# A change to a kernel

A Trainium2 kernel in raw Bass. Each change is traced through the code before it is run; then its result is given, and at the end why.

## The inputs

From the reference program:

~~~python
kernel_name = 'mk_prb_d1_jaxref_r4_a6d52a'
~~~

The reference program's inputs, by name, type and shape:

~~~text
L0_attn_x: float32 [1, 4096, 256]
L0_attn_Wq: float32 [256, 256]
L0_attn_bq: float32 [256]
L0_attn_Wk: float32 [256, 256]
L0_attn_bk: float32 [256]
L0_attn_Wv: float32 [256, 256]
L0_attn_bv: float32 [256]
L0_attn_Wo: float32 [256, 256]
L0_attn_bo: float32 [256]
L0_attn_gamma: float32 [256]
L0_attn_beta: float32 [256]
L0_attn_W1: float32 [256, 1024]
L0_attn_b1: float32 [1024]
L0_attn_W2: float32 [1024, 256]
L0_attn_b2: float32 [256]
L0_ffn_gate_w: float32 [8, 256]
L0_ffn_gate_b: float32 [8]
L0_ffn_up_w: float32 [8, 816, 256]
L0_ffn_up_b: float32 [8, 816]
L0_ffn_gp_w: float32 [8, 816, 256]
L0_ffn_gp_b: float32 [8, 816]
L0_ffn_down_w: float32 [8, 256, 816]
L0_ffn_down_b: float32 [8, 256]
~~~

## The kernel

This version passes the check below. Parts that the changes do not touch are left out, as marked.

~~~python
import concourse.bass as bass
from concourse import mybir
from collections import namedtuple
from contextlib import ExitStack
import numpy as np
F32, F32R = mybir.dt.float32, mybir.dt.float32r
I32, U32 = mybir.dt.int32, mybir.dt.uint32
ALU, ACT, AX = mybir.AluOpType, mybir.ActivationFunctionType, mybir.AxisListType
ds = bass.ds
P = 128
S, D, H, DH, WIN = 4096, 256, 8, 32, 64
KC = D // P
F1 = 4 * D
FC1 = F1 // P
E, F = 8, 816
NT = S // P
GT = 4
YB = 4
XB = 4
FILLS = 6
GN = GT * P
NG = S // GN
# ... lines 23 to 28 stand in the diff
REC = D + 2
# ... lines 30 to 36 left out
DV = 4
GA = 3
BIW = 2 * FCH
# ... lines 40 to 42 left out
C_ID, C_TRI, C_ONE, C_REV, C_TOK, C_BLK = 0, P, 2 * P, 3 * P, 3 * P + E, 3 * P + E + NT
C_EPS = C_BLK + NB
C_HOT = C_EPS + 1
C_W = C_HOT + 1
C_MID, C_LAST, C_FIRST = C_W, C_W + 2 * P, C_W + 4 * P
C_ALL = C_W + 6 * P
def constants():
# ... lines 50 to 60 left out
    c[:, C_BLK:C_BLK + NB] = BT * np.arange(NB)[None, :]
    c[:, C_EPS] = EPS
# ... lines 63 to 72 stand in the diff
HI = ("X",)
assert all(len(uses) % 2 == 0 for uses in SEGMENTS.values())
Turn = namedtuple("Turn", "seg g f")
LEADING, OPENING, CLOSING, TRAILING = Turn("lead", 0, 0), Turn("first", 0, 0), Turn("last", NG - 1, NG - 2), Turn("tail", NG, NG - 1)
# ... lines 77 to 85 left out
def m_use(name, turn):
    n = SEGMENTS[turn.seg].index(name)
    return n % 2, uses_before(turn, lambda uses: len(uses) // 2) + n // 2
def hi_use(name, turn):
    def rounded(uses):
        return sum(u.startswith(HI) for u in uses)
    uses = SEGMENTS[turn.seg]
    return uses_before(turn, rounded) + rounded(uses[:uses.index(name)])
# ... lines 94 to 104 stand in the diff
        def sems(names):
            return [ctx.enter_context(nc.semaphore(n)) for n in names.split()]
        def phase():
            stack = ExitStack()
            def tile(name, shape, dtype=F32):
                return stack.enter_context(nc.sbuf_tensor(name, [P, *shape] if isinstance(shape, list) else shape, dtype))
            return stack, tile
        bank = [ctx.enter_context(nc.psum_tensor(f"bank{i}", [P, 512], F32)) for i in range(8)]
# ... lines 113 to 115 left out
        cst = tile("cst", [C_W])
        ident, eps = cst[:, C_ID:C_ID + P], cst[:, C_EPS:C_EPS + 1]
        xn = tile("xn", [NT, D])
# ... lines 119 to 125 stand in the diff
        w1_s = tile("w1_s", [2, KC, F1], F32R)
# ... lines 127 to 131 left out
        gb_b = tile("gb_b", [E])
        col = tile("col", [3 * KC + FC1])
# ... lines 134 to 137 left out
        zrec = tile("zrec", [REC])
        q = tile("q", [KC, GN])
        nbq = tile("nbq", [KC])
        v = tile("v", [WT, H, DH])
        sm = tile("sm", [2, H, 2 * P])
# ... lines 143 to 156 stand in the diff
        r8i = [tile(f"r8i_{n}", [E], I32) for n in range(2)]
        rb, fold = tile("rb", [NB, E]), tile("fold", [NT, E])
# ... lines 159 to 177 left out
        bias = tile("bias", [2, BIW])
# ... lines 179 to 191 left out
        const_loaded, small_loaded, zrec_ready, xs_filled, pads_filled = sems("const_loaded small_loaded zrec_ready xs_filled pads_filled")
# ... lines 193 to 209 stand in the diff
        gelu_hi, gelu_split = sems("gelu_hi gelu_split")
        gu_loaded, dw_loaded, bi_loaded, xr_loaded = (sems(f"{n}_0 {n}_1") for n in ("gu_loaded", "dw_loaded", "bi_loaded", "xr_loaded"))
        gu_hi, gu_hi_act, gu_split, dw_hi, dw_split, dw_split_pool = sems("gu_hi gu_hi_act gu_split dw_hi dw_split dw_split_pool")
        ct_full, ct_hi, ct_split = sems("ct_full ct_hi ct_split")
        gu_full, gs_ready, z_ready, hf_ready, hhi_ready, h_split, pad_high = sems("gu_full gs_ready z_ready hf_ready hhi_ready h_split pad_high")
        y_full, y_ready, y_kept = sems("y_full y_ready y_kept")
# ... lines 216 to 221 left out
        passed = dict(zip((mybir.EngineType.SP, mybir.EngineType.Pool, mybir.EngineType.DVE), sems("passed_sp passed_pool passed_dve")))
        def one(ap):
            return ap.rearrange("p o d -> p (o d)")
        def spread(ap, shape):
            return ap.rearrange("p (n o) -> p n o", o=1).to_broadcast(shape)
# ... lines 227 to 236 stand in the diff
            eng.wait_ge(m_free[b], n + 1)
            for k in range(2):
                eng.wait_ge(scattered[k], 16 * NT)
# ... lines 240 to 244 left out
        def settle(eng):
            eng.sem_inc(passed[eng.engine])
# ... lines 247 to 264 left out
        def _(sp):
            for g in range(XB):
# ... lines 267 to 273 stand in the diff
            for n in range(4):
# ... lines 275 to 289 stand in the diff
                sp.dma_start(xs_dram.rearrange("(n p) c -> p n c", p=P)[:, rows_at:rows_at + SLOTS // P // FILLS, :],
# ... lines 291 to 316 stand in the diff
                sp.dma_start(dst, records[ds(e, 1)].rearrange("o p w -> p (o w)"), cond=new).then_inc(loaded, 16)
# ... lines 318 to 329 left out
            def load_dw(b, p, wait=True):
# ... lines 331 to 338 left out
                for at, of, cs in ((slice(0, P), slice(0, P), whole), (slice(0, WIN), slice(0, WIN), tail), (slice(WIN, P), slice(0, WIN), tail)):
                    sp.dma_start(raw_dw[at, p, cs], dw_rec[ds(e, 1), of, cs].rearrange("o p w -> p (o w)"), cond=new).then_inc(dw_loaded[p], 16)
            def load_bias(b, p, wait=True):
                if wait:
                    sp.wait_ge(z_ready, (b - 1) * FCH)
# ... lines 344 to 364 stand in the diff
            sp.wait_ge(slots_ready, 1)
# ... lines 366 to 369 left out
            sp.wait_ge(m_full[b], n + 1)
# ... lines 371 to 408 left out
            sp.wait_ge(out_stored, 16 * NG)
        @block.gpsimd
        def _(pool):
            def load_dense(n):
                src, _, chunks, width = DENSE[n]
                if n >= 2:
# ... lines 415 to 427 stand in the diff
                nc.gpsimd.tensor_copy(hi, w).then_inc(wraw_hi, 1)
                pool.wait_ge(wraw_hi, n + 1)
                nc.gpsimd.tensor_tensor(lo, w, hi.bitcast(F32), ALU.subtract).then_inc(wraw_split, 1)
# ... lines 431 to 434 left out
                pool.wait_ge(slot_step, done[0])
# ... lines 436 to 441 stand in the diff
            for n in range(5):
                dst, ahead = other[n % 2], 1 << n
                follow(nc.gpsimd.tensor_tensor(dst[:, ahead:NT, :], src[:, ahead:NT, :], src[:, 0:NT - ahead, :], ALU.add))
                follow(nc.gpsimd.tensor_copy(dst[:, 0:ahead, :], src[:, 0:ahead, :]))
# ... lines 446 to 453 stand in the diff
                follow(nc.gpsimd.tensor_tensor(fold[:, :, :], rt[11][:, :, :], sel[:, :, :], ALU.mult))
# ... lines 455 to 458 left out
            def scatter(g):
                for j in range(GT):
                    t = g * GT + j
                    for k in range(2):
                        nc.gpsimd.tensor_copy(stage[:, k, 0:D], one(xn[:, ds(t, 1), :])).then_inc(staged, 1)
                        nc.gpsimd.tensor_copy(stage[:, k, D:REC], one(meta[:, k, ds(t, 1), :])).then_inc(staged, 1)
                        nc.gpsimd.tensor_copy(sidx[:, k:k + 1], slot[:, k, ds(t, 1)]).then_inc(staged, 1)
                        pool.wait_ge(staged, t * 6 + (3 * k + 3))
                        settle(pool)
                        nc.gpsimd.indirect_dma_start(xs_dram, bass.IndirectOffsetOnAxis(sidx[:, k:k + 1], 0), stage[:, k, :], None).then_inc(scattered[k], 16)
                    for k in range(2):
                        pool.wait_ge(scattered[k], t * 16 + 16)
                    settle(pool)
            def residual(g):
                pool.wait_ge(xres_loaded, g * 16 + 16)
                for j in range(GT):
                    pool.wait_ge(x2_ready, g * GT + (j + 1))
                    nc.gpsimd.tensor_tensor(xres[:, j, :], xres[:, j, :], x2[:, j, :], ALU.add).then_inc(x2_half, 1)
                    pool.wait_ge(x2_half, g * GT + (j + 1))
                    nc.gpsimd.tensor_tensor(xres[:, j, :], xres[:, j, :], b2_b, ALU.add).then_inc(x2_summed, 1)
# ... lines 479 to 490 stand in the diff
            def keep_meta(b, p):
# ... lines 492 to 498 left out
            def dw_low(b, p, c):
                cs = slice(c * D, (c + 1) * D)
# ... lines 501 to 529 left out
            blocks_of(pool, body)
# ... lines 531 to 562 stand in the diff
                nc.scalar.activation(q[:, c, :], bk[:, :], ACT.Identity, bias=nbq[:, c:c + 1], scale=-SCALE).then_inc(m_free[b], 1)
            def v_copy(at, j):
# ... lines 565 to 570 stand in the diff
                for c in range(KC):
# ... lines 572 to 586 left out
            def gelu(at):
                for c in range(FC1):
# ... lines 589 to 591 left out
                        act.wait_ge(gelu_split, at.g * FC1 + (c - 1))
# ... lines 593 to 603 stand in the diff
            for j in range(WT):
# ... lines 605 to 607 left out
            def turn(at):
                g, more = at.g, at.seg != "last"
                for j in range(GT):
# ... lines 611 to 625 left out
                        probs(at, j + 1, 2)
# ... lines 627 to 647 stand in the diff
                x2_hi(at)
# ... lines 649 to 680 left out
            def body(b, p):
                act.wait_ge(bi_loaded[p], through(b, p, 16))
                more = not isinstance(b, int) or b < NB - 1
# ... lines 684 to 698 left out
            blocks_of(act, body)
# ... lines 700 to 727 stand in the diff
                ins.then_inc(route, 1)
                dve.wait_ge(route, steps[0])
# ... lines 730 to 738 stand in the diff
                link(nc.vector.tensor_tensor(scratch[:, :, :], scratch[:, :, :], rev, ALU.mult))
# ... lines 740 to 743 left out
            def route_second():
                link(nc.vector.scalar_tensor_tensor(rt[3][:, :, :], one1[:, :, :], -3e38, logits[:, :, :], ALU.mult, ALU.add))
                pick(rt[3], r1[2], one2, rt[4], r1[3])
                link(nc.vector.tensor_tensor(rt[7][:, :, :], logits[:, :, :], spread(r1[0][:, :], big), ALU.subtract))
                link(nc.vector.tensor_tensor(r1[5][:, :], r1[2][:, :], r1[0][:, :], ALU.subtract))
                assert steps[0] == ROUTE_EXP
                link(nc.vector.tensor_tensor(rt[9][:, :, :], one1[:, :, :], one2[:, :, :], ALU.add))
                assert steps[0] == ROUTE_PICKS
            def route_weights():
# ... lines 753 to 757 left out
                link(nc.vector.tensor_copy(meta[:, 0, :, 1], r1[9][:, :]))
                link(nc.vector.tensor_tensor(meta[:, 1, :, 1], r1[9][:, :], r1[6][:, :], ALU.mult))
# ... lines 760 to 771 stand in the diff
                link(nc.vector.tensor_scalar(r8i[1][:, :], r8i[0][:, :], BT.bit_length() - 1, None, ALU.logical_shift_right))
                link(nc.vector.tensor_scalar(r8[0][:, :], r8i[1][:, :], float(BT), None, ALU.mult))
                src = r8[0]
                for n in range(3):
                    dst, ahead = r8[1 + n], 1 << n
                    link(nc.vector.tensor_tensor(dst[:, ahead:E], src[:, ahead:E], src[:, 0:E - ahead], ALU.add))
                    link(nc.vector.tensor_copy(dst[:, 0:ahead], src[:, 0:ahead]))
                    src = dst
                nc.vector.tensor_tensor(r8[4][:, :], r8[3][:, :], r8[0][:, :], ALU.subtract).then_inc(starts_ready, 1)
# ... lines 781 to 789 left out
            def full(name, at):
                b, n = m_use(name, at)
                dve.wait_ge(m_full[b], n + 1)
# ... lines 793 to 807 stand in the diff
                b, n = m_use("BO", at)
                dve.wait_ge(free, n + 1)
                dve.sem_inc(bo_ready, 1)
# ... lines 811 to 828 left out
            def normalise(at, j):
                n = at.g * GT + j
                bk, free = full(f"O{j}", at)
# ... lines 832 to 837 left out
            def attention_stats(at, j):
                n = at.g * GT + (j + 1)
                b, use = m_use(f"A{j}", at)
# ... lines 841 to 854 left out
            def x2_lo(at, n):
                bk, free = full(f"X{n}", at)
                cs = slice(n * BT, (n + 1) * BT)
# ... lines 858 to 861 left out
            def dense_sum(at, j):
# ... lines 863 to 865 left out
                dve.wait_ge(x2_summed, at.f * GT + (j + 1))
# ... lines 867 to 879 stand in the diff
                    ahead = more or j < GT - 1
# ... lines 881 to 889 left out
# ... lines 890 to 921 stand in the diff
# ... lines 922 to 1012 left out
        def _(pe):
            def passes(dst, lhs, rhs, start, stop):
# ... lines 1015 to 1043 stand in the diff
                    bo, no = m_use(other, at)
                    if bo != b:
                        pe.wait_ge(m_free[bo], no + 1)
                if not isinstance(n, int) or n > 0:
                    pe.wait_ge(m_free[b], n)
                return m_bank[b], m_full[b]
            every = slice(None)
            def parts(w, k, cs):
# ... lines 1052 to 1074 stand in the diff
                for k in range(KC):
                    ins = passes(bk[:, 0:D], pair(xw_h, xw_l, every, k, slice(j * P, (j + 1) * P)), parts(wv_s, k, every), k == 0, k == KC - 1)
                ins.then_inc(full, 1)
# ... lines 1078 to 1125 left out
            def widen(at):
                bk, full = take("F0", at)
                for n in range(2):
                    b, k = m_use(f"X{n}", at)
                    pe.wait_ge(m_free[b], k + 1)
                    cs = slice(n * BT, (n + 1) * BT)
# ... lines 1132 to 1134 left out
                for c in range(1, FC1):
                    bk, full = take(f"F{c}", at)
# ... lines 1137 to 1139 left out
            def narrow(at, j, chunks):
                for c in chunks:
                    if c == 0:
                        bk, full = take(f"Y{j}", at)
                    else:
                        b, _ = m_use(f"Y{j}", at)
                        bk, full = m_bank[b], m_full[b]
                    if j == 0:
                        pe.wait_ge(gelu_split, at.f * FC1 + (c + 1))
                    ins = passes(bk[:, 0:D], pair(h_h, h_l, every, c, slice(j * P, (j + 1) * P)), parts(w2_s, c, every), c == 0, c == FC1 - 1)
# ... lines 1150 to 1160 stand in the diff
                    bv = col[:, 2 * KC + FC1 + k:2 * KC + FC1 + k + 1].to_broadcast([P, P])
# ... lines 1162 to 1174 stand in the diff
                b, use = m_use(f"K{n}", LEADING)
                pe.wait_ge(m_free[b], use + 1)
            scores(LEADING, GT)
# ... lines 1178 to 1183 stand in the diff
            def turn(at):
                g, more = at.g, at.seg != "last"
                def fill(j, *chunks):
                    if at.seg != "first":
                        narrow(at, j, chunks)
# ... lines 1189 to 1193 left out
                def half_slot(j):
                    turn_probs(at, j, 2)
# ... lines 1196 to 1238 stand in the diff
                    values(at, 2)
# ... lines 1240 to 1313 left out
    gate = a["L0_ffn_gate_w"].T.reshape(KC, P, E).transpose(1, 0, 2)
# ... lines 1315 to 1332 left out
    for n, (name, last) in enumerate((("gp_b", 0), ("up_b", WIN))):
# ... lines 1334 to 1348 left out
~~~

## The check

Each version is built for the chip and then run in the instruction-level simulator with its race detector on. The run must end, and the outputs must be finite and agree with the reference within bounds. A version can fail by a data race, a semaphore race, a deadlock, NaN or inf, wrong values, a read of memory that it has not written, or a refusal by the build. The simulator fills memory that was never written with NaN and refuses most reads of bytes that still belong to an earlier tile. The race detector takes semaphore waits and drains, with what follows from them, as order. Queue order serves between TensorE's matmuls and transposes, except in the row-tile case below; on another engine it does not order a compute instruction's write after an earlier compute instruction's read, whatever the distance. It also counts as data races, when nothing orders them, two engines on one PSUM bank and 32-partition quadrant, reads included; two matmuls from different row tiles of one tiling mode into one bank and quadrant; and two Pool instructions in which different Q7 cores both read or both write the same 16 partitions, the cores being counted from each operand's start partition. A wait on an engine's compute instruction covers its earlier compute instructions. Most reads of SBUF or PSUM bytes last written under another tensor's name are refused, padding included.

## Change 1, to the kernel above

~~~diff
--- before.py
+++ after.py
@@ -23,6 +23,8 @@
 WT = GT + 1
 WN = WT * P
 PADROWS = S + 2 * WIN
+GH = NG // 2
+LW = 32
 BT = 2 * P
 NB = (2 * S - E) // BT + E
 SLOTS = NB * BT
@@ -63,10 +65,10 @@
     c[FR, C_HOT] = 1
     return c
 V = [f"V{j}" for j in range(WT)]
-LEAD = ["XT0", "XT1", "XT2", "Q0", "Q1", "K0", "K1", "K2", "K3"] + V
-TURN = (["Y0", "Y1", "O0", "XT0", "XT1", "A0", "Y2", "O1", "XT2", "A1", "Q0", "Q1", "K0", "K1", "O2", "K2", "K3", "V0", "V1",
+LEAD = ["Q0", "Q1", "K0", "K1", "K2", "K3"] + V + ["BO"]
+TURN = (["Y0", "Y1", "O0", "A0", "Y2", "O1", "A1", "Q0", "Q1", "K0", "O2", "K1", "V1",
          "A2", "V2", "O3", "V3", "A3", "V4", "Y3", "X0", "X1"] + [f"F{c}" for c in range(FC1)])
-FIRST = ["C", "BO"] + [u for u in TURN if u[0] != "Y"]
+FIRST = ["O0", "A0", "C0", "C1"] + [u for u in TURN if u[0] != "Y" and u not in ("O0", "A0")]
 LAST = [u for u in TURN if u not in LEAD]
 TAIL = [f"Y{j}" for j in range(GT)]
 SEGMENTS = dict(lead=LEAD, first=FIRST, mid=TURN, last=LAST, tail=TAIL)
@@ -94,11 +96,11 @@
 PAIRS = 4
 def tile_at(turn, j):
     return 0 if turn.seg == "lead" else turn.g * GT + j
-ROUTE_EXP, ROUTE_PICKS = 14, 15
+ROUTE_EXP, ROUTE_PICKS = 15, 16
 ROUTE_SLOTS = 23
 SMALL = 9
 def program(nc, x, wq, wk, wv, wo, w1, w2, gate, rows, cols, gu_rec, dw_rec, bi_rec, const, out):
-    xn_dram = nc.dram_tensor("xn_dram", (PADROWS, D), F32, kind="Internal").ap()
+    xt_dram = nc.dram_tensor("xt_dram", (KC, P, PADROWS), F32, kind="Internal").ap().rearrange("k p s -> p k s")
     xs_dram = nc.dram_tensor("xs_dram", (SLOTS, REC), F32, kind="Internal").ap()
     y_dram = nc.dram_tensor("y_dram", (2 * S, D), F32, kind="Internal").ap()
     with ExitStack() as ctx:
@@ -119,7 +121,7 @@
         blk_e = tile("blk_e", (1, 2 * NB), I32)
         dense, tile = phase()
         wq_s, wk_s, wv_s = (tile(n, [2, KC, D], F32R) for n in ("wq_s", "wk_s", "wv_s"))
-        xwin = tile("xwin", [WT, D])
+        xwin = tile("xwin", [KC, WN])
         xw_h, xw_l = (tile(n, [KC, WN], F32R) for n in ("xw_h", "xw_l"))
         k = tile("k", [KC, WN])
         wo_s = tile("wo_s", [KC, D])
@@ -143,14 +145,15 @@
         wide_share = tile("wide_share", [2, D])
         least, total, share = (tile(n, [2, KC, PAIRS]) for n in ("least", "total", "share"))
         first, tile = phase()
-        gate_s = tile("gate_s", [KC, E])
+        gate_s = tile("gate_s", [KC, LW])
         wraw = tile("wraw", [2, KC * F1])
         xg = tile("xg", [XB, GT, D])
-        xt = tile("xt", [2, KC, GN])
+        xt = tile("xt", [GH, KC, GN])
+        lt = tile("lt", [2, GN])
         st6 = tile("st6", [2, GT, 6])
         mv = tile("mv", [2, GT, 2])
         sd = tile("sd", [2, GT])
-        rstd = tile("rstd", [2, GT])
+        rstd, shift = tile("rstd", [2, GT]), tile("shift", [2, GT])
         rt = [tile(f"rt{n}", [NT, E]) for n in range(12)]
         r1 = [tile(f"r1_{n}", [NT]) for n in range(10)]
         r8 = [tile(f"r8_{n}", [E]) for n in range(6)]
@@ -193,17 +196,18 @@
         wraw_loaded = sems("wraw_loaded_0 wraw_loaded_1")
         wraw_hi, wraw_split = sems("wraw_hi wraw_split")
         xg_loaded = sems("xg_loaded_0 xg_loaded_1 xg_loaded_2 xg_loaded_3")
-        xn_stored = sems("xn_stored_0 xn_stored_1")
-        stats6, stats_ready, sd_ready, rstd_ready, xn_ready, xn_kept = sems("stats6 stats_ready sd_ready rstd_ready xn_ready xn_kept")
-        xt_full, xt_copied, gate_full = sems("xt_full xt_copied gate_full")
+        xt_stored = sems("xt_stored_0 xt_stored_1 xt_stored_2 xt_stored_3")
+        stats6, stats_ready, sd_ready, rstd_ready, shift_ready, xn_ready = sems("stats6 stats_ready sd_ready rstd_ready shift_ready xn_ready")
+        xt_full, xt_copied, gate_zero, gate_full, lt_copied, logits_full = sems("xt_full xt_copied gate_zero gate_full lt_copied logits_full")
         route, route_exp, slots_ready, counts_kept, starts_ready, slot_step = sems("route route_exp slots_ready counts_kept starts_ready slot_step")
         staged, = sems("staged")
         scattered = sems("scattered_0 scattered_1")
-        win_loaded, xres_loaded = sems("win_loaded xres_loaded")
+        win_loaded, xw_hi, xw_split, xres_loaded = sems("win_loaded xw_hi xw_split xres_loaded")
         m_full, m_free = sems("m_full_0 m_full_1"), sems("m_free_0 m_free_1")
         m_hi, = sems("m_hi")
         s_full, masked = sems("s_full masked")
         t_full, t_free = sems("t_full_0 t_full_1"), sems("t_free_0 t_free_1")
+        k_kept, v_kept = sems("k_kept v_kept")
         nbq_ready, probs_ready, share_kept, share_ready = sems("nbq_ready probs_ready share_kept share_ready")
         bo_ready, xb_ready, ln6, ln_stats, ln_sd, ln_rstd, scaled, x2_ready, x2_half, x2_summed = sems(
             "bo_ready xb_ready ln6 ln_stats ln_sd ln_rstd scaled x2_ready x2_half x2_summed")
@@ -227,10 +231,10 @@
         def across(ap, shape):
             return ap.rearrange("p (o n) -> p o n", o=1).to_broadcast(shape)
         def wait_first_done(eng):
-            for stored in xn_stored:
-                eng.wait_ge(stored, 16 * NG // 2)
-            eng.wait_ge(xn_kept, NG)
-            eng.wait_ge(gate_full, NG + 2)
+            for stored in xt_stored:
+                eng.wait_ge(stored, 16 * (NG // GH))
+            eng.wait_ge(xn_ready, NT)
+            eng.wait_ge(logits_full, 2)
             eng.wait_ge(wraw_split, len(DENSE))
         def wait_dense_done(eng):
             b, n = m_use("Y3", TRAILING)
@@ -267,7 +271,8 @@
                 sp.dma_start(xg[:, g], x_g[g]).then_inc(xg_loaded[g], 16)
                 if g == 0:
                     sp.dma_start(cst[:, :], const[:, 0:C_W]).then_inc(const_loaded, 16)
-            sp.dma_start(gate_s[:, :, :], gate).then_inc(small_loaded, 16)
+            sp.wait_ge(gate_zero, 1)
+            sp.dma_start(gate_s[:, :, 0:E], gate).then_inc(small_loaded, 16)
             sp.dma_start(gb_b[:, :], rows[4:5, 0:E].to_broadcast([P, E])).then_inc(small_loaded, 16)
             sp.dma_start(col[:, :], cols).then_inc(small_loaded, 16)
             sp.dma_start(masks[:, :, :].rearrange("p n c -> p (n c)"), const[:, C_W:C_ALL]).then_inc(small_loaded, 16)
@@ -275,15 +280,13 @@
                 sp.dma_start(rowb[:, n, :], rows[n:n + 1, :].to_broadcast([P, D])).then_inc(small_loaded, 16)
             sp.dma_start(wo_s[:, :, :], wo.rearrange("(c p) n -> p c n", p=P)).then_inc(small_loaded, 16)
             sp.wait_ge(zrec_ready, 2)
-            sp.dma_start(xn_dram[0:WIN, :], zrec[0:WIN, 0:D]).then_inc(pads_filled, 16)
-            sp.dma_start(xn_dram[WIN + S:PADROWS, :], zrec[0:WIN, 0:D]).then_inc(pads_filled, 16)
-            def store_xn(g):
+            for pad in (slice(0, WIN), slice(WIN + S, PADROWS)):
+                sp.dma_start(xt_dram[:, :, pad], zrec[:, 0:KC * WIN].rearrange("p (k s) -> p k s", k=KC)).then_inc(pads_filled, 16)
+            def store_xt(g):
+                sp.wait_ge(xt_copied, g * KC + KC)
+                sp.dma_start(xt_dram[:, :, WIN + g * GN:WIN + (g + 1) * GN], xt[:, g % GH]).then_inc(xt_stored[g % GH], 16)
+            def load_again(g):
                 sp.wait_ge(xn_ready, g * GT + GT)
-                sp.dma_start(xn_dram[g * GN + WIN:(g + 1) * GN + WIN, :].rearrange("(t p) d -> p t d", p=P), xg[:, g % XB]).then_inc(xn_stored[g % 2], 16)
-            def load_again(g):
-                sp.wait_ge(xn_stored[g % 2], 16 * (g // 2 + 1))
-                sp.wait_ge(xn_kept, g + 1)
-                sp.wait_ge(xt_full, g + 1)
                 sp.dma_start(xg[:, g % XB], x_g[g + XB]).then_inc(xg_loaded[g % XB], 16)
             def fill(n):
                 rows_at = n * (SLOTS // P // FILLS)
@@ -291,26 +294,25 @@
                              across(zrec[:, :], [P, SLOTS // P // FILLS, REC])).then_inc(xs_filled, 16)
             assert SLOTS // P % FILLS == 0
             def load_group(g):
-                sp.dma_start(xwin[:, :, :], xn_dram[ds(g * GN, WN), :].rearrange("(t p) d -> p t d", p=P)).then_inc(win_loaded, 16)
+                sp.dma_start(xwin[:, :, :], xt_dram[:, :, ds(g * GN, WN)]).then_inc(win_loaded, 16)
             def load_residual(g):
                 sp.dma_start(xres[:, :, :], x_g[ds(g, 1)].rearrange("o p t d -> p (o t) d")).then_inc(xres_loaded, 16)
-            store_xn(0)
             for g in range(XB):
-                store_xn(g + 1)
                 load_again(g)
-                if g == 1:
-                    sp.wait_ge(pads_filled, 32)
-                    load_group(0)
-            for g in range(XB + 1, NG):
-                for n in range(2):
-                    fill(2 * (g - XB - 1) + n)
-                store_xn(g)
+                store_xt(g)
+            sp.wait_ge(pads_filled, 32)
+            for g in range(2):
+                sp.wait_ge(xt_stored[g], 16)
+            load_group(0)
+            for g in range(XB, NG):
+                store_xt(g)
+            sp.wait_ge(xt_stored[2], 16)
+            sp.wait_ge(xw_split, 1)
+            load_group(1)
+            for n in range(FILLS):
+                fill(n)
             wait_first_done(sp)
             load_residual(0)
-            b, n = m_use("XT2", LEADING)
-            sp.wait_ge(m_full[b], n + 1)
-            settle(sp)
-            load_group(1)
             def load_record(dst, records, b, loaded):
                 e = sp.value_load(blk_e[0:1, ds(b, 1)], min_val=0, max_val=E - 1)
                 new = sp.value_load(blk_e[0:1, ds(b + NB, 1)], min_val=0, max_val=1)
@@ -344,21 +346,17 @@
                 settle(sp)
                 load_record(bias[:, p], bi_rec, b, bi_loaded[p])
             def turn(at):
-                if at.seg != "last":
-                    b, n = m_use("XT2", at)
-                    sp.wait_ge(m_full[b], n + 1)
-                    settle(sp)
-                if at.seg == "first":
-                    load_group(2)
-                    return
                 b, n = m_use("Y3", at)
                 sp.wait_ge(m_free[b], n + 1)
                 settle(sp)
                 load_residual(at.g)
-            turn(OPENING)
+            sp.wait_ge(xw_split, 2)
+            load_group(2)
             with sp.Fori(0, NG - 3) as f:
+                sp.wait_ge(xw_split, f + 3)
+                settle(sp)
+                load_group(f + 3)
                 turn(Turn("mid", f + 1, f))
-                load_group(f + 3)
             turn(Turn("mid", NG - 2, NG - 3))
             b, n = m_use("V4", Turn("mid", NG - 2, NG - 3))
             sp.wait_ge(m_full[b], n + 1)
@@ -415,13 +413,22 @@
                     pool.wait_ge(wraw_split, n - 1)
                 pool.dma_start(wraw[:, n % 2, 0:chunks * width].rearrange("p (c n) -> p c n", c=chunks),
                                src.rearrange("(c p) n -> p c n", p=P)).then_inc(wraw_loaded[n % 2], 16)
+            nc.gpsimd.memset(gate_s[:, :, :], 0.0).then_inc(gate_zero, 1)
             load_dense(0)
             nc.gpsimd.memset(zrec[:, :], 0.0).then_inc(zrec_ready, 1)
             pool.wait_ge(zrec_ready, 1)
             nc.gpsimd.iota(zrec[:, D:D + 1].bitcast(I32), [[0, 1]], base=2 * S, channel_multiplier=1).then_inc(zrec_ready, 1)
+            def split_window(g, cs):
+                pool.wait_ge(win_loaded, g * 16 + 16)
+                settle(pool)
+                nc.gpsimd.tensor_copy(xw_h[:, :, cs], xwin[:, :, cs]).then_inc(xw_hi, 1)
+                pool.wait_ge(xw_hi, g + 1)
+                nc.gpsimd.tensor_tensor(xw_l[:, :, cs], xwin[:, :, cs], xw_h[:, :, cs].bitcast(F32), ALU.subtract).then_inc(xw_split, 1)
             for n, (_, dst, chunks, width) in enumerate(DENSE):
                 if n + 1 < len(DENSE):
                     load_dense(n + 1)
+                else:
+                    split_window(0, slice(0, WN))
                 pool.wait_ge(wraw_loaded[n % 2], 16 * (n // 2 + 1))
                 w = wraw[:, n % 2, 0:chunks * width]
                 hi, lo = (dst[:, part].rearrange("p c n -> p (c n)") for part in range(2))
@@ -436,6 +443,12 @@
             def add_bias(g):
                 for j in range(GT):
                     nc.gpsimd.tensor_tensor(xb[:, j, :], one(xn[:, ds(g * GT + j, 1), :]), bo_b, ALU.add).then_inc(xb_ready, 1)
+            b, n = m_use("V4", LEADING)
+            pool.wait_ge(m_full[b], n + 1)
+            split_window(1, slice(WIN, WN))
+            wait_first_done(pool)
+            pool.wait_ge(bo_ready, 1)
+            add_bias(0)
             big = [P, NT, E]
             pool.wait_ge(counts_kept, 1)
             src, other = rt[5], [rt[10], rt[11]]
@@ -446,8 +459,6 @@
                 src = dst
             follow(nc.gpsimd.tensor_tensor(rt[11][:, :, :], src[:, :, :], rt[5][:, :, :], ALU.subtract))
             follow(nc.gpsimd.tensor_tensor(rt[11][:, :, :], rt[11][:, :, :], rt[3][:, :, :], ALU.add))
-            pool.wait_ge(bo_ready, 1)
-            add_bias(0)
             pool.wait_ge(starts_ready, 1)
             follow(nc.gpsimd.tensor_tensor(rt[11][:, :, :], rt[11][:, :, :], across(r8[4][:, :], big), ALU.add))
             for k, sel in enumerate((rt[2], rt[6])):
@@ -479,12 +490,18 @@
             pool.wait_ge(small_loaded, 16 * SMALL)
             pool.wait_ge(xs_filled, 16 * FILLS)
             pool.wait_ge(slots_ready, 1)
-            pool.wait_ge(xn_kept, NG)
-            with pool.Fori(0, NG - 1) as g:
+            with pool.Fori(0, NG - 2) as g:
                 scatter(g)
                 residual(g)
                 settle(pool)
                 add_bias(g + 1)
+                pool.wait_ge(m_hi, g * 2 + 1)
+                settle(pool)
+                split_window(g + 2, slice(WIN, WN))
+                settle(pool)
+            scatter(NG - 2)
+            residual(NG - 2)
+            add_bias(NG - 1)
             scatter(NG - 1)
             residual(NG - 1)
             wait_dense_done(pool)
@@ -531,32 +548,40 @@
             send(NB - 1, (NB - 1) % 2)
         @block.scalar
         def _(act):
-            def sqrt_group(g, par):
+            def sqrt_group(g):
                 act.wait_ge(stats_ready, g * GT + GT)
-                nc.scalar.activation(sd[:, par], mv[:, par, :, 1], ACT.Sqrt, bias=eps).then_inc(sd_ready, 1)
-            def copy_group(g, par):
-                act.wait_ge(xn_ready, g * GT + GT)
-                nc.scalar.activation(xn[:, ds(g * GT, GT), :], xg[:, par], ACT.Copy).then_inc(xn_kept, 1)
+                nc.scalar.activation(sd[:, g % 2], mv[:, g % 2, :, 1], ACT.Sqrt, bias=eps).then_inc(sd_ready, 1)
+            def normalise_group(g):
+                act.wait_ge(shift_ready, g + 1)
+                for t in range(GT):
+                    nc.scalar.activation(xn[:, g * GT + t, :], xg[:, g % XB, t, :], ACT.Identity, bias=shift[:, g % 2, t:t + 1],
+                                         scale=rstd[:, g % 2, t:t + 1]).then_inc(xn_ready, 1)
+            def copy_group(g):
                 act.wait_ge(xt_full, g + 1)
-                act.wait_ge(gate_full, g + 1)
+                if g >= GH:
+                    act.wait_ge(gate_full, 1)
+                    act.wait_ge(xt_stored[g % GH], 16)
                 for k in range(KC):
-                    nc.scalar.activation(xt[:, par % 2, k, :], bank[2 * (par % 2) + k][:, :], ACT.Copy).then_inc(xt_copied, 1)
-            act.sem_inc(xt_copied, 4)
+                    nc.scalar.activation(xt[:, g % GH, k, :], bank[2 * (g % 2) + k][:, :], ACT.Copy).then_inc(xt_copied, 1)
+            def copy_logits(h):
+                act.wait_ge(gate_full, h + 1)
+                nc.scalar.activation(lt[:, h, :], bank[4 + h][:, :], ACT.Copy).then_inc(lt_copied, 1)
             act.wait_ge(const_loaded, 16)
-            with act.Fori(0, NG // XB) as i:
-                sqrt_group(i * XB, 0)
-                for par in range(XB):
-                    if par + 1 < XB:
-                        sqrt_group(i * XB + (par + 1), (par + 1) % 2)
-                    copy_group(i * XB + par, par)
+            sqrt_group(0)
+            for g in range(NG):
+                if g + 1 < NG:
+                    sqrt_group(g + 1)
+                normalise_group(g)
+                if g >= 1:
+                    copy_group(g - 1)
+                if g == GH + 2:
+                    copy_logits(0)
+            copy_group(NG - 1)
+            copy_logits(1)
             def full(name, at):
                 b, n = m_use(name, at)
                 act.wait_ge(m_full[b], n + 1)
                 return m_bank[b]
-            def window_hi(at, n):
-                w = BT if n < 2 else P
-                bk = full(f"XT{n}", at)
-                nc.scalar.activation(xw_h[:, :, n * BT:n * BT + w], bk[:, :].rearrange("p (k c) -> p k c", k=KC)[:, :, 0:w], ACT.Copy).then_inc(m_hi, 1)
             def q_copy(at, c):
                 b, _ = m_use(f"Q{c}", at)
                 bk = full(f"Q{c}", at)
@@ -565,6 +590,10 @@
                 b, n = m_use(f"V{j}", at)
                 bk = full(f"V{j}", at)
                 nc.scalar.activation(v[:, j, :, :], bk[:, 0:D].rearrange("p (h d) -> p h d", d=DH), ACT.Copy).then_inc(m_free[b], 1)
+            def v_front(at):
+                b, n = m_use("V1", at)
+                act.wait_ge(m_full[b], n + 1)
+                nc.scalar.activation(v[:, 0, :, :], v[:, GT, :, :], ACT.Copy).then_inc(v_kept, 1)
             def probs(at, j, r):
                 n = tile_at(at, j)
                 act.wait_ge(masked, n * H + (2 * r + 2))
@@ -593,11 +622,8 @@
                     nc.scalar.activation(h1[:, c % 2, :], bk[:, :], ACT.Gelu, bias=col[:, 4 + c:5 + c]).then_inc(m_free[b], 1)
                     act.wait_ge(m_free[b], n + 1)
                     nc.scalar.activation(h_h[:, c, :], h1[:, c % 2, :], ACT.Copy).then_inc(gelu_hi, 1)
-            act.sem_inc(t_free[1], 1)
             act.wait_ge(small_loaded, 16 * SMALL)
             nc.scalar.activation(nbq[:, :], col[:, 0:KC], ACT.Copy, scale=-SCALE).then_inc(nbq_ready, 1)
-            for n in range(3):
-                window_hi(LEADING, n)
             act.wait_ge(nbq_ready, 1)
             for c in range(KC):
                 q_copy(LEADING, c)
@@ -627,21 +653,17 @@
                     shares_copy(g, j)
                     if ahead:
                         probs(at, j + 1, 3)
-                    if more and j == 0:
-                        window_hi(at, 0)
-                        window_hi(at, 1)
-                    elif more and j == 1:
-                        window_hi(at, 2)
-                    elif more and j == 2:
-                        v_copy(at, 0)
+                    if more and j == 2:
+                        v_front(at)
                         v_copy(at, 1)
-                    elif more:
+                    elif more and j == 3:
                         v_copy(at, 3)
                     if at.seg == "first" and j == 1:
                         act.wait_ge(route, ROUTE_EXP)
                         nc.scalar.activation(rt[8][:, :, :], rt[7][:, :, :], ACT.Exp).then_inc(route_exp, 1)
                         nc.scalar.activation(r1[6][:, :], r1[5][:, :], ACT.Exp).then_inc(route_exp, 1)
                 if more:
+                    act.wait_ge(v_kept, g + 1)
                     v_copy(at, 4)
                 act.wait_ge(ln_stats, g * GT + GT)
                 nc.scalar.activation(sd2[:, :], mv2[:, :, 1], ACT.Sqrt, bias=eps).then_inc(ln_sd, 1)
@@ -700,28 +722,25 @@
         @block.vector
         def _(dve):
             dve.wait_ge(const_loaded, 16)
-            def statistics(g, i, par):
-                dve.wait_ge(xg_loaded[par], i * 16 + 16)
+            def statistics(g):
+                dve.wait_ge(xg_loaded[g % XB], g // XB * 16 + 16)
                 for t in range(GT):
-                    nc.vector.bn_stats(st6[:, par % 2, t, :], xg[:, par, t, :]).then_inc(stats6, 1)
+                    nc.vector.bn_stats(st6[:, g % 2, t, :], xg[:, g % XB, t, :]).then_inc(stats6, 1)
                 dve.wait_ge(stats6, g * GT + GT)
-                settle(dve)
                 for t in range(GT):
-                    nc.vector.bn_aggr(mv[:, par % 2, t, :], st6[:, par % 2, t, :]).then_inc(stats_ready, 1)
-            def standardise(g, par):
-                dve.wait_ge(stats_ready, g * GT + GT)
+                    nc.vector.bn_aggr(mv[:, g % 2, t, :], st6[:, g % 2, t, :]).then_inc(stats_ready, 1)
+            def shift_group(g):
                 dve.wait_ge(sd_ready, g + 1)
-                nc.vector.reciprocal(rstd[:, par % 2], sd[:, par % 2]).then_inc(rstd_ready, 1)
+                if g >= 2:
+                    dve.wait_ge(xn_ready, (g - 1) * GT)
+                nc.vector.reciprocal(rstd[:, g % 2], sd[:, g % 2]).then_inc(rstd_ready, 1)
                 dve.wait_ge(rstd_ready, g + 1)
-                for t in range(GT):
-                    nc.vector.tensor_scalar(xg[:, par, t, :], xg[:, par, t, :], mv[:, par % 2, t, 0:1], rstd[:, par % 2, t:t + 1],
-                                            ALU.subtract, ALU.mult).then_inc(xn_ready, 1)
-            with dve.Fori(0, NG // XB) as i:
-                statistics(i * XB, i, 0)
-                for par in range(XB):
-                    if par + 1 < XB:
-                        statistics(i * XB + (par + 1), i, par + 1)
-                    standardise(i * XB + par, par)
+                nc.vector.scalar_tensor_tensor(shift[:, g % 2], mv[:, g % 2, :, 0], -1.0, rstd[:, g % 2], ALU.mult, ALU.mult).then_inc(shift_ready, 1)
+            statistics(0)
+            for g in range(NG):
+                if g + 1 < NG:
+                    statistics(g + 1)
+                shift_group(g)
             steps = [0]
             def link(ins):
                 steps[0] += 1
@@ -730,9 +749,12 @@
             big = [P, NT, E]
             rev = across(cst[:, C_REV:C_REV + E], big)
             logits, one1, one2 = rt[0], rt[2], rt[6]
-            dve.wait_ge(gate_full, NG + 2)
             dve.wait_ge(small_loaded, 16 * SMALL)
-            link(nc.vector.tensor_tensor(logits[:, :, :], bank[4][:, 0:NT * E].rearrange("p (t e) -> p t e", e=E), across(gb_b[:, :], big), ALU.add))
+            for h in range(2):
+                dve.wait_ge(logits_full, h + 1)
+                link(nc.vector.tensor_tensor(logits[:, h * NT // 2:(h + 1) * NT // 2, :].rearrange("p (n t) e -> p n t e", t=GT),
+                                             bank[4 + h][:, :].rearrange("p (t n c) -> p n t c", t=GT, n=GH)[:, :, :, 0:E],
+                                             gb_b[:, :].rearrange("p (a b e) -> p a b e", a=1, b=1).to_broadcast([P, GH, GT, E]), ALU.add))
             def pick(values, top, sel, scratch, index):
                 link(nc.vector.tensor_reduce(top[:, :], values[:, :, :], AX.X, ALU.max))
                 link(nc.vector.tensor_tensor(scratch[:, :, :], values[:, :, :], spread(top[:, :], big), ALU.is_equal))
@@ -760,12 +782,12 @@
                 for k in range(2):
                     link(nc.vector.tensor_scalar(meta[:, k, :, 0].bitcast(I32), cst[:, C_TOK:C_TOK + NT], float(k * S), None, ALU.add))
             def route_starts(at):
-                bk, free = full("C", at)
                 for n, part in enumerate((rt[3], rt[5])):
-                    ins = nc.vector.tensor_copy(part[:, :, :], bk[:, n * NT * E:(n + 1) * NT * E].rearrange("p (t e) -> p t e", e=E))
-                ins.then_inc(free, 1)
-                b, n = m_use("C", at)
-                dve.wait_ge(m_free[b], n + 1)
+                    bk, free = full(f"C{n}", at)
+                    nc.vector.tensor_copy(part[:, :, :], bk[:, 0:NT * E].rearrange("p (t e) -> p t e", e=E)).then_inc(free, 1)
+                for n in range(2):
+                    b, use = m_use(f"C{n}", at)
+                    dve.wait_ge(m_free[b], use + 1)
                 dve.sem_inc(counts_kept, 1)
                 link(nc.vector.tensor_reduce(r8[5][:, :], rt[5][:, :, :].rearrange("p t e -> p e t"), AX.X, ALU.add))
                 link(nc.vector.tensor_scalar(r8i[0][:, :], r8[5][:, :], float(BT - 1), None, ALU.add))
@@ -793,15 +815,17 @@
                 if name.startswith(HI):
                     dve.wait_ge(m_hi, hi_use(name, at) + 1)
                 return m_bank[b], m_free[b]
-            def window_lo(at, n):
-                w = BT if n < 2 else P
-                bk, free = full(f"XT{n}", at)
-                cs = slice(n * BT, n * BT + w)
-                nc.vector.tensor_tensor(xw_l[:, :, cs], bk[:, :].rearrange("p (k c) -> p k c", k=KC)[:, :, 0:w], xw_h[:, :, cs].bitcast(F32), ALU.subtract).then_inc(free, 1)
-            def k_copy(at, n):
+            def k_lead(n):
                 c, half = n // 2, n % 2
-                bk, free = full(f"K{n}", at)
+                bk, free = full(f"K{n}", LEADING)
                 nc.vector.tensor_scalar(k[:, c, half * WN // 2:(half + 1) * WN // 2], bk[:, 0:WN // 2], col[:, 2 + c:3 + c], None, ALU.add).then_inc(free, 1)
+            def k_front(at):
+                full("K0", at)
+                nc.vector.tensor_copy(k[:, :, 0:P], k[:, :, GN:WN]).then_inc(k_kept, 1)
+                dve.wait_ge(k_kept, at.g + 1)
+            def k_copy(at, c):
+                bk, free = full(f"K{c}", at)
+                nc.vector.tensor_scalar(k[:, c, P:WN], bk[:, :], col[:, 2 + c:3 + c], None, ALU.add).then_inc(free, 1)
             def add_bv(at):
                 bk, free = full("BO", at)
                 nc.vector.tensor_tensor(bo_b, bk[:, 0:D], bo_b, ALU.add).then_inc(free, 1)
@@ -867,13 +891,12 @@
                 bk, free = full(f"Y{j}", at)
                 nc.vector.tensor_tensor(one(xn[:, ds(at.f * GT + j, 1), :]), bk[:, 0:D], xres[:, j, :], ALU.add).then_inc(free, 1)
             dve.sem_inc(t_free[0], 1)
-            for n in range(3):
-                window_lo(LEADING, n)
+            dve.sem_inc(t_free[1], 1)
+            for n in range(4):
+                k_lead(n)
             route_first()
-            for n in range(4):
-                k_copy(LEADING, n)
-            route_second()
             masked_min(LEADING, GT, range(PAIRS), begin)
+            add_bv(LEADING)
             def turn(at):
                 g, more = at.g, at.seg != "last"
                 for j in range(GT):
@@ -890,32 +913,27 @@
                     if ahead:
                         masked_min(at, j + 1, (1, 2, 3), mask)
                     if more and j == 2:
+                        k_front(at)
                         k_copy(at, 0)
-                        k_copy(at, 1)
                     if j:
                         attention_stats(at, j - 1)
                     if j == 0 and at.seg == "first":
                         wait_first_done(dve)
-                        route_starts(at)
-                        add_bv(at)
+                        route_second()
                     elif j == 0:
                         dense_sum(at, 0)
                         dense_sum(at, 1)
                     elif j == 1 and at.seg != "first":
                         dense_sum(at, 2)
                     normalise(at, j)
-                    if more and j == 0:
-                        window_lo(at, 0)
-                        window_lo(at, 1)
-                    elif more and j == 1:
-                        window_lo(at, 2)
-                    elif more and j == 2:
-                        k_copy(at, 2)
-                        k_copy(at, 3)
+                    if more and j == 2:
+                        k_copy(at, 1)
                     if at.seg == "first":
                         if j == 1:
+                            route_starts(at)
+                        elif j == 2:
                             route_weights()
-                        elif j == 2:
+                        elif j == 3:
                             route_blocks()
                 if at.seg != "first":
                     dve.wait_ge(x2_summed, at.f * GT + GT)
@@ -1015,29 +1033,34 @@
                 nc.tensor.matmul(dst, lhs[0], rhs[0], start=start, stop=False)
                 nc.tensor.matmul(dst, lhs[0], rhs[1], start=False, stop=False)
                 return nc.tensor.matmul(dst, lhs[1], rhs[0], start=False, stop=stop)
-            pe.sem_inc(gate_full, 2)
             pe.wait_ge(const_loaded, 16)
-            pe.wait_ge(small_loaded, 16 * SMALL)
-            def turn_group(g, par):
+            def turn_group(g):
                 pe.wait_ge(xn_ready, g * GT + GT)
-                pe.wait_ge(xt_copied, g * 2 + 2)
+                if g >= 2:
+                    pe.wait_ge(xt_copied, (g - 2) * KC + KC)
                 for k in range(KC):
                     for t in range(GT):
-                        ins = nc.tensor.transpose(bank[2 * (par % 2) + k][:, t * P:(t + 1) * P], xg[:, par, t, k * P:(k + 1) * P], ident)
+                        ins = nc.tensor.transpose(bank[2 * (g % 2) + k][:, t * P:(t + 1) * P], xn[:, g * GT + t, k * P:(k + 1) * P], ident)
                 ins.then_inc(xt_full, 1)
-            def gate_group(g, par):
-                pe.wait_ge(xt_copied, g * 2 + 6)
+            def gate_groups(h):
+                pe.wait_ge(xt_copied, (h + 1) * GH * KC)
+                for k in range(KC):
+                    for n in range(GH):
+                        ins = nc.tensor.matmul(bank[4 + h][n * LW:(n + 1) * LW, :], gate_s[:, k, :], xt[:, n, k, :], start=(k == 0), stop=(k == KC - 1))
+                ins.then_inc(gate_full, 1)
+            def turn_logits(h):
+                pe.wait_ge(lt_copied, h + 1)
                 for t in range(GT):
-                    for k in range(KC):
-                        ins = nc.tensor.matmul(bank[4][:, ds(g * (GT * E) + t * E, E)], xt[:, par % 2, k, t * P:(t + 1) * P], gate_s[:, k, :],
-                                               start=(k == 0), stop=(k == KC - 1))
-                ins.then_inc(gate_full, 1)
-            with pe.Fori(0, NG // XB) as i:
-                turn_group(i * XB, 0)
-                for par in range(XB):
-                    if par + 1 < XB:
-                        turn_group(i * XB + (par + 1), par + 1)
-                    gate_group(i * XB + par, par)
+                    ins = nc.tensor.transpose(bank[4 + h][:, t * P:(t + 1) * P], lt[:, h, t * P:(t + 1) * P], ident)
+                ins.then_inc(logits_full, 1)
+            for g in range(GH + 1):
+                turn_group(g)
+            pe.wait_ge(small_loaded, 16 * SMALL)
+            gate_groups(0)
+            for g in range(GH + 1, NG):
+                turn_group(g)
+            turn_logits(0)
+            gate_groups(1)
             def take(name, at, after=()):
                 b, n = m_use(name, at)
                 for other in after:
@@ -1052,23 +1075,22 @@
                 return [w[:, part, k, cs] for part in range(2)]
             def pair(h, l, *index):
                 return [h[index], l[index]]
-            def window(at, n):
-                bk, full = take(f"XT{n}", at)
-                for j in range(2 * n, min(2 * n + 2, WT)):
-                    for k in range(KC):
-                        ins = nc.tensor.transpose(bk[:, k * BT + (j % 2) * P:k * BT + (j % 2) * P + P], xwin[:, j, k * P:(k + 1) * P], ident)
-                ins.then_inc(full, 1)
             def query(at, c):
-                bk, full = take(f"Q{c}", at, ("XT2",) if c == 0 else ("XT1",))
+                bk, full = take(f"Q{c}", at)
                 for k in range(KC):
                     ins = passes(bk[:, :], parts(wq_s, k, slice(c * P, (c + 1) * P)), pair(xw_h, xw_l, every, k, slice(WIN, WIN + GN)), k == 0, k == KC - 1)
                 ins.then_inc(full, 1)
-            def keys(at, n):
+            def keys_lead(n):
                 c, half = n // 2, n % 2
-                bk, full = take(f"K{n}", at)
+                bk, full = take(f"K{n}", LEADING)
                 for k in range(KC):
                     ins = passes(bk[:, 0:WN // 2], parts(wk_s, k, slice(c * P, (c + 1) * P)),
                                  pair(xw_h, xw_l, every, k, slice(half * WN // 2, (half + 1) * WN // 2)), k == 0, k == KC - 1)
+                ins.then_inc(full, 1)
+            def keys(at, c):
+                bk, full = take(f"K{c}", at)
+                for k in range(KC):
+                    ins = passes(bk[:, :], parts(wk_s, k, slice(c * P, (c + 1) * P)), pair(xw_h, xw_l, every, k, slice(P, WN)), k == 0, k == KC - 1)
                 ins.then_inc(full, 1)
             def values(at, j):
                 bk, full = take(f"V{j}", at)
@@ -1150,11 +1172,10 @@
                 if c == FC1 - 1:
                     ins.then_inc(full, 1)
             def counts(at):
-                bk, full = take("C", at)
                 pe.wait_ge(route, ROUTE_PICKS)
                 for n, ones in enumerate((C_TRI, C_ONE)):
-                    ins = nc.tensor.matmul(bk[:, n * NT * E:(n + 1) * NT * E], cst[:, ones:ones + P], rt[9][:, :, :].rearrange("p t e -> p (t e)"), start=True, stop=True)
-                ins.then_inc(full, 1)
+                    bk, full = take(f"C{n}", at)
+                    nc.tensor.matmul(bk[:, 0:NT * E], cst[:, ones:ones + P], rt[9][:, :, :].rearrange("p t e -> p (t e)"), start=True, stop=True).then_inc(full, 1)
             def project_bv(at):
                 bk, full = take("BO", at)
                 for k in range(KC):
@@ -1162,13 +1183,12 @@
                     ins = nc.tensor.matmul(bk[:, 0:D], bv, wo_s[:, k, :], start=(k == 0), stop=(k == KC - 1))
                 ins.then_inc(full, 1)
             pe.wait_ge(wraw_split, 3)
-            pe.wait_ge(win_loaded, 16)
-            for n in range(3):
-                window(LEADING, n)
+            pe.wait_ge(xw_split, 1)
             query(LEADING, 0)
             query(LEADING, 1)
+            turn_logits(1)
             for n in range(4):
-                keys(LEADING, n)
+                keys_lead(n)
             values(LEADING, 0)
             values(LEADING, 1)
             for n in (2, 3):
@@ -1178,6 +1198,7 @@
             for j in range(2, WT):
                 values(LEADING, j)
             scores(OPENING, 1)
+            project_bv(LEADING)
             for b in range(2):
                 pe.wait_ge(m_free[b], len(LEAD) // 2)
             wait_first_done(pe)
@@ -1196,43 +1217,33 @@
                     turn_probs(at, j, 3)
                     turn_shares(at, j)
                 begin_slot(0)
-                if at.seg == "first":
-                    counts(at)
-                    project_bv(at)
                 fill(0, *range(FC1))
                 half_slot(0)
                 fill(1, *range(FC1))
                 times_v(at, 0)
-                if more:
-                    pe.wait_ge(win_loaded, g * 16 + 32)
-                    window(at, 0)
-                    window(at, 1)
                 scores(at, 2)
                 begin_slot(1)
+                if at.seg == "first":
+                    counts(at)
                 fill(2, 0, 1, 2, 3)
                 half_slot(1)
                 fill(2, 4, 5, 6, 7)
                 times_v(at, 1)
-                if more:
-                    window(at, 2)
                 scores(at, 3)
                 begin_slot(2)
                 if more:
+                    pe.wait_ge(xw_split, g + 2)
                     query(at, 0)
                 half_slot(2)
                 if more:
                     query(at, 1)
                     keys(at, 0)
-                    keys(at, 1)
                 times_v(at, 2)
                 if more:
-                    keys(at, 2)
-                    keys(at, 3)
-                    values(at, 0)
+                    keys(at, 1)
                     values(at, 1)
-                    for n in (2, 3):
-                        b, use = m_use(f"K{n}", at)
-                        pe.wait_ge(m_free[b], use + 1)
+                    b, use = m_use("K1", at)
+                    pe.wait_ge(m_free[b], use + 1)
                     scores(at, GT)
                 begin_slot(3)
                 if more:
~~~

### Trace

1. Hunks in order.
 - Constants: GH and LW added.
 - Use lists: LEAD, TURN and FIRST rewritten. XT uses go, C becomes C0/C1, BO moves to LEAD, K becomes K0/K1 per turn.
 - ROUTE_EXP/PICKS become 15/16.
 - `xt_dram` replaces `xn_dram`; `xwin` is reshaped.
 - `gate_s` is padded to 32, `xt` gets four slots, `lt` and `shift` are new.
 - Semaphores are renamed and added, and `wait_first_done` is rewritten.
 - SP: stores transposed groups, then loads windows on `xw_split`.
 - Pool: zeroes `gate_s`, splits windows, calls `add_bias(0)` earlier.
 - ACT: normalises into `xn`, copies `xt` and `lt`, adds `v_front`.
 - DVE: statistics are unrolled, logits come from banks 4 and 5, `k_lead`/`k_front` are new, `k_copy` is rewritten, and the route pieces move to other slots.
 - PE: gate matmuls on column tiles, `turn_logits`, counts in `begin_slot(1)`'s place, `project_bv(LEADING)`.

2. Sizes. S=4096 and GN=512 give NG=8 and GH=4; WN=640, KC=2. Use lists: LEAD has 6+5+1=12 names. TURN has 22+8=30. FIRST is 30 less four Y plus two C, so 28. LAST is 30-8=22, TAIL 4. All are even, so the assert holds.

3. Statistics. Does `bn_aggr` of group 2 overwrite `mv[:, 0]` while `shift_group(0)` still reads it? DVE first executes `dve.wait_ge(stats6, g * GT + GT)`, which is 12, and those increments come from instructions behind `shift_group(0)`. That wait covers it. ACT's read of slot 0 is closed by `sd_ready` 1. `rstd` for g=2 waits `xn_ready` 4, which is group 0's last. The value is -mean*rstd as bias and rstd as scale, which is right.

4. Transposes and gate. PE `turn_group(4)` waits `xt_copied` 6, so groups 0..2 are copied. `gate_groups(0)` waits 8; ACT reaches `copy_group(3)` at g=4. `copy_group(4)` waits `gate_full` 1 and `xt_stored[0]` 16. `copy_logits(0)` runs at g=6, and `gate_groups(1)` waits 16. No cycle appears. The four gate outputs start at partitions 0, 32, 64, 96 of bank 4 or 5. The Trainium skill (PSUM) says `first_mm` clears the bank on the written quadrants only, so interleaved n groups do not clear each other. The padding of `gate_s` is written by Pool's memset before `gate_zero`, then by the DMA behind it.

5. Logits layout. The transpose of `lt` puts group n, column c, tile t at bank column t*128+n*32+c. The view "p (t n c) -> p n t c" picks that, and row 16h+4n+t of `logits` matches. The two additions are at block level, before `k_lead`, so later PE scores that wait on K frees come after the reads of banks 4 and 5. One extra link agrees with 14 to 15 and 15 to 16.

6. Windows. Window 0 spans padded columns 0..639, so it needs the pad and groups 0 and 1; both are waited for. Window 1 needs groups 0, 1, 2; `xt_stored[2]` is waited for at 16. Store 6 on the same semaphore is issued only after ACT saw store 2 done, so the counts are not mixed. `split_window(1)` waits V4's `m_full` before rewriting the split window.

7. Lead uses. Q0..BO alternate banks; BO is m-bank 1, use 5. PE then waits `m_free` 6 on both, and DVE supplies BO's free in `add_bv(LEADING)`, after `masked_min(LEADING, ...)`. Pool's last dense weights do not depend on PE, so `wait_first_done(pe)` is met.

8. First turn, uses on the m banks. FIRST begins `["O0", "A0", "C0", "C1"]` followed by O1, A1, Q0. With six LEAD uses before, bank 0 has O0 as use 6, C0 as use 7, O1 as use 8. Bank 1 has A0 as use 6, C1 as use 7, A1 as use 8. Does each consumer release in an order PE can follow?

9. PE side. After `begin_slot(1)` it runs `counts(at)`, which takes C0 and C1, then `half_slot(1)`, then `times_v(at, 1)`. The body of `times_v` is left out. The old list has O0 between Y1 and XT0, exactly where `times_v(at, 0)` stands between `fill(1, ...)` and `window(at, 0)`; likewise O1 lies between Y2 and XT2. So `times_v(at, 1)` issues O1. `take` executes `pe.wait_ge(m_free[b], n)` with n=8 for O1: six lead frees, O0's, and C0's.

10. DVE side. C0's free comes only from `route_starts`: `nc.vector.tensor_copy(part[:, :, :], ...).then_inc(free, 1)`. At j=0 DVE runs `route_second()` then `normalise(at, 0)`, which reads O0. That supplies `route` 16 for `counts`. At j=1 it runs `attention_stats(at, 0)`, then `normalise(at, j)`, and only after that `if j == 1: route_starts(at)`.

11. Can `normalise(at, 1)` finish before `route_starts`? Its first line is `bk, free = full(f"O{j}", at)`, which waits `m_full[0]` for 9: six leads, O0, C0, O1. PE has delivered 8 after C0. The ninth needs `m_free[0]` to be 8, while it stands at 7, since O0 is the last one released. The missing increment sits behind the DVE wait itself.

12. Does another instruction supply the eighth free? A0 and C1 are on bank 1. Bank 0's next use after C0 is O1 itself. ACT's frees in this turn (Q0, V1 and so on) belong to later uses, which PE has not produced. The old order avoided this: C stood before O0, and `route_starts` ran before `normalise(at, 0)`. Nothing breaks the cycle.

13. Remaining places. In mid turns the order O1, A1, Q0, Q1, K0, O2, K1, V1 matches PE. `k_front` and `k_copy(at, 0)` precede `normalise(at, 2)`, so K0 is released before O2 is needed, and K1 is released after it. That contrast confirms that the C pair alone is misplaced. The space total cannot be formed from the printed lines.

14. Weighing. The C0/O1 cycle involves only counts fixed by program order and holds on every schedule, in the first turn, before any output is stored. No certain race or refusal was found ahead of it. The forecast is that PE stands at O1's take, DVE at O1's full wait, and the run never ends.

Verdict before the run: it deadlocks (chance of passing: 4 in 100).

### Result

The version deadlocked.

~~~text
DeadlockException: Deadlock detected!
simulate(): machine quiescent with 29 timeline(s) still parked — deadlock:
  core 0 I-125: parked on SemWait { wait: SyncWait { sync_type: semaphore, id: 140, ant_name: Some("xw_split"), wait_mode: sem_ge_reg, wait_value: None, wait_reg: Some("SP_tmp_122") }, receive_overhead_ns: 0 }
  core 0 I-1853: parked on SemWait { wait: SyncWait { sync_type: semaphore, id: 150, ant_name: Some("t_full_1"), wait_mode: sem_ge_imm, wait_value: Some(5), wait_reg: None }, receive_overhead_ns: 8 }
  core 0 I-2922: parked on SemWait { wait: SyncWait { sync_type: semaphore, id: 142, ant_name: Some("m_full_0"), wait_mode: sem_ge_imm, wait_value: Some(9), wait_reg: None }, receive_overhead_ns: 11 }
  core 0 I-4349: parked on SemWait { wait: SyncWait { sync_type: semaphore, id: 144, ant_name: Some("m_free_0"), wait_mode: sem_ge_imm, wait_value: Some(8), wait_reg: None }, receive_overhead_ns: 12 }
[cut]
~~~

## Trying a fix

Steps 8 to 12 of the trace found this fault. The message's `m_full_0` at 9 is DVE in `normalise(at, 1)`; `m_free_0` at 8 is PE taking O1. The missing C0 release must come before that DVE wait; `xw_split` and `t_full_1` are likely followers. The message is cut.

~~~diff
--- before.py
+++ after.py
@@ -926,11 +926,11 @@
                     elif j == 1 and at.seg != "first":
                         dense_sum(at, 2)
+                    elif j == 1:
+                        route_starts(at)
                     normalise(at, j)
                     if more and j == 2:
                         k_copy(at, 1)
                     if at.seg == "first":
-                        if j == 1:
-                            route_starts(at)
-                        elif j == 2:
+                        if j == 2:
                             route_weights()
                         elif j == 3:
~~~

DVE now reads C0 and C1 after `attention_stats(at, 0)` and releases both before waiting for O1. PE issues the pair before `half_slot(1)`, and `route_second` at slot 0 has already supplied step 16, so no reverse wait appears. Use numbers and the order of the route links stay unchanged. The main risk is a second fault later in the run, such as a race in the new window or value copies, which the deadlock hid. Chance of passing: 66 in 100.

The patched version passed the check.

The pass confirms that freeing C0 and C1 ahead of `normalise(at, 1)` removes the deadlock, and that no second fault in the check lay behind it; the patched version was not run on a chip. The patch cures the fault. It places `normalise(at, 1)` behind the whole linked chain of `route_starts(at)`, although the two copies and their frees would do. The try's "no reverse wait appears" rested in part on bodies that are not printed, among them that of `times_v` and what `begin_slot` and `half_slot` call; the pass bears it out. The printed lines show no other place to mend.

## Why change 1 failed

The rule comes from the code: a bank's uses are consumed in list order, and each use after the first waits for the frees of all earlier ones. A consumer may therefore wait for a later use of a bank only after it has issued its own releases of that bank's earlier uses; earlier uses that another engine consumes are that engine's to release, and that release must not depend on the waiting consumer getting past its wait. In the earlier kernel `C` led `FIRST`, and `route_starts(at)` ran at j = 0 before `normalise(at, 0)`.

A chip would hang too (not run): the Trainium skill's page on debugging hangs lists unsatisfiable semaphore waits as a cause.

The trace in hindsight. Step 11 decided it, on the counts of steps 8 to 10. Three side remarks are false. Step 4 lets the DMA behind `gate_zero` write the padding of `gate_s`; it writes only `gate_s[:, :, 0:E]`, so the padding comes from the memset alone, without effect on the verdict. Step 7: "Pool's last dense weights do not depend on PE". `split_window(0, ...)` stands before the last weight split and waits for `win_loaded`; that load follows `xt_stored`, hence `xt_copied` and TensorE's transposes. Those come earlier, so no cycle results. Step 11: "Its first line is" the `full` call; the first is `n = at.g * GT + j`, without effect. Step 9 inferred from the old use list that the left-out `times_v` takes O1; the parked wait on `m_free_0` supports it. The failing run left the computed values and the later turns open; the patched version's pass settles both within the check's bounds, and bears out step 13 that the C pair alone was misplaced.

To carry over. When bank uses are reordered or a producer or consumer is moved, compare for each bank the producer's order of uses with the consumer's order of releases, including any wait for a later use placed ahead of an earlier use's release.
